# A change to a kernel

A Trainium2 kernel in raw Bass. Each change is traced through the code before it is run; then its result is given, and at the end why.

## The inputs

From the reference program:

~~~python
kernel_name = 'mk_xattn_ffn_d1_seqx_r2_d04c1f'
~~~

The reference program's inputs, by name, type and shape:

~~~text
x: float32 [8, 512, 512]
ctx_1024: float32 [8, 77, 512]
mask_BxSxS2_bk1: bool [8, 512, 77]
L0_xattn_W_merge: float32 [512, 512]
L0_xattn_b_merge: float32 [512]
L0_ffn_sim_matrix: float32 [512, 16]
L0_ffn_gates: float32 [16]
L0_ffn_q_proj: float32 [16, 512, 64]
L0_ffn_k_proj: float32 [16, 512, 64]
L0_ffn_v_proj: float32 [16, 512, 64]
L0_ffn_o_proj: float32 [16, 64, 512]
~~~

## The kernel

This version passes the check below. Parts that the changes do not touch are left out, as marked.

~~~python
from contextlib import ExitStack
import concourse.bass as bass
from concourse import mybir
ALU = mybir.AluOpType
ACT = mybir.ActivationFunctionType
AX = mybir.AxisListType
F32 = mybir.dt.float32
F32R = mybir.dt.float32r
U8 = mybir.dt.uint8
U32 = mybir.dt.uint32
P = 128
NEG_INF = -1.0e9
CAUSAL_FILL = -1.0e30
LN_EPS = 1e-5
NORM_FLOOR = 1e-12
HEAD_SCALE = 0.125
LEAD = 17
LATE_QK = 2
QK_T_AT = ({15: 0, 18: 1, 31: 2, 34: 3},
           {15: 0, 18: 1, 26: 2, 32: 3})
SCORES_AT = ({18: 0, 20: 1, 34: 2, 36: 3},
             {18: 0, 20: 1, 28: 2, 33: 3})
INVERT_AT = ({19: 0, 21: 1, 35: 2, 37: 3},
            {19: 0, 21: 1, 29: 2, 34: 3})
PROBS_T_AT = ({21: 0, 23: 1, 37: 2, 39: 3},
              {21: 0, 23: 1, 30: 2, 34: 3})
SCALE_AT = ({20: 0, 22: 1, 36: 2, 38: 3}, {20: 0, 22: 1, 30: 2, 34: 3})
GATES_T_AT = {11: 0, 29: 1}
SPREAD_SLOT = 16
SPREAD_1_SLOT = 3
LAST_SPREAD_AT = {31: (0, 1), 34: (2,), 36: (3,)}
VALUES_AT = ({25: 0, 41: 1}, {25: 0, 35: 1})
MIX_AT = ({26: (0, 0), 27: (0, 1), 28: (0, 2), 29: (0, 3),
# ... lines 34 to 36 left out
MIX_LO_AT = tuple({k + 1: job for k, job in at.items()} for at in MIX_AT)
PROJECT_AT = ({k + 2: job + ((0, 1),) for k, job in MIX_AT[0].items()},
# ... lines 39 to 41 left out
STORE_Y_AT = ({31: 0, 33: 1, 47: 2, 48: 3}, {38: 0, 39: 1, 47: 2, 48: 3})
Y_AT = ({31: 0, 32: 1, 47: 2, 48: 3},
        {38: 0, 39: 1, 41: 2, 42: 3})
GATES_1_SLOT, GATES_3_SLOT = 0, 1
ADD_AT = {0: (), 1: (0, 1), 2: (2,), 3: (3,), 4: (4,), 5: (5,), 6: (6,), 7: (7,)}
SUM_SLOT, NORM_SLOT, H_T_SLOT = 2, 4, 6
X1_HIGH_SLOT, X1_MOMENTS_SLOT, X1_SCORE_SLOT, X1_INV_SLOT, X1_LOW_SLOT = 2, 3, 4, 5, 6
SLICE_SLOT = 6
G_AT = {17: 0, 19: 1, 21: 2, 23: 3}
G_OUT_AT = 24
CENTRE_AT, CTX_T_AT = 21, {22: (0,), 23: (2,)}
X1_LEAD = 5
CTX_1_SLOT, SCORE_4_SLOT, ATT_4_SLOT = 1, 3, 4
WO_AT = {9 + 2 * n: n for n in range(8)}
WO_LOAD_AT = {5: 0, 11: 1}
RESID_SLOT = 25
class Seq:
    def __init__(self):
        self.base, self.k, self.static = 0, 0, 0
    def step(self):
        self.k += 1
        return self.base + self.k
    def now(self):
        return self.base + self.k
    def bank(self):
        return (self.static + self.k - 1) % 2
    def enter(self, turn, per):
        assert per % 2 == 0
        self.first = self.base + self.k
        self.base, self.static, self.k = self.first + per * turn, self.first, 0
    def leave(self, per, turns):
        assert self.k == per, (self.k, per)
        self.base = self.static = self.first + per * turns
        self.k = 0
def products(a, b):
    return ((a[0], b[0]), (a[0], b[1]), (a[1], b[0]))
def cross_attention_then_experts_kernel(nc, x, x_t, ctx_in, mask, merge_t, bias, sim, gates, w_qkv, w_o, out):
    B, S, D = x.shape
    C = ctx_in.shape[1]
    E = sim.shape[1]
    DH = w_qkv.shape[2] // E // 3
    TILES = S // P
    KC = D // P
    Q3 = 3 * DH
    PW = 2 * Q3
    PAIRS = E // 2
    SLOTS = TILES * PAIRS
    OC = E * DH // P
    CP = C + 1
    N_TILES = B * TILES
    W_COLS = w_qkv.shape[1] * w_qkv.shape[2]
    assert TILES == 4 and KC == 4 and PAIRS == 8 and DH == 64 and SLOTS == 32 and B == 8 and CP % 2 == 0
    x2_dram = nc.dram_tensor("x2_scratch", (B, S, D), F32, kind="Internal").ap()
    gates_dram = nc.dram_tensor("gates_scratch", (B, 2, E, 2 * P), F32, kind="Internal").ap()
    merge_dram = nc.dram_tensor("merge_scratch", (TILES, 2, P, D), F32, kind="Internal").ap()
    whole = ExitStack()
    with whole:
        def sb(name, shape, dt=F32):
            return whole.enter_context(nc.sbuf_tensor(name, shape, dt))
        def ps(name):
            return whole.enter_context(nc.psum_tensor(name, [P, 512], F32))
        def sem(name):
            return whole.enter_context(nc.semaphore(name))
        def pair(name, shape):
            return (sb(name + "_hi", shape, F32R), sb(name + "_lo", shape, F32R))
        W_CHUNK = E + W_COLS // KC
        with ExitStack() as under:
            def raw(name, shape):
                return under.enter_context(nc.sbuf_tensor(name, shape, F32))
# ... lines 111 to 116 left out
            XT = [raw(f"XT{p}", [P, D]) for p in range(2)]
# ... lines 118 to 121 left out
        V = pair("V", [P, TILES, 2, DH])
# ... lines 123 to 126 left out
        W_raw = W_raw[:].rearrange("p (c n) -> p c n", c=KC)
        Wv = [w[:].rearrange("p (c n) -> p c n", c=KC) for w in Wqkv]
        simn = [w[:, :, 0:E] for w in Wv]
        G = (sb("G_hi", [CP, D], F32R), G_lo_over)
# ... lines 131 to 135 left out
        neg_sig = sb("neg_sig", [P, E])
        neg_half = sb("neg_half", [P, TILES])
        eps = sb("eps", [P, 1])
        ctxT = sb("ctxT", [P, KC, 2, CP], F32R)
        MASK = sb("MASK", [P, X1_LEAD, C], U8)
        limit = [sb(f"limit{p}", [P, C]) for p in range(2)]
        sc = [sb(f"sc{p}", [P, C]) for p in range(2)]
# ... lines 143 to 148 left out
        x1_scale = [sb(f"x1_scale{p}", [P, 1]) for p in range(2)]
# ... lines 150 to 154 left out
        H = sb("H", [P, D])
        hT = [(sb(f"hT{p}_hi", [P, D], F32R), hT_lo_over[p]) for p in range(2)]
# ... lines 157 to 167 left out
        RW = sb("RW", [P, TILES, E])
# ... lines 169 to 189 left out
        xt_first = [XT[0][:], XT[1][:], probs[0][:], probs[1][:], spare_wo[:, 4, :]]
        x1_parts = [hT[n % 2] for n in range(TILES)] + [[part[:, 0:D] for part in probsT_all]]
# ... lines 192 to 194 left out
        sim_f = scratch[0][:, 0:KC * E].rearrange("p (c e) -> p c e", c=KC)
        sim_sq = scratch[0][:, KC * E:2 * KC * E].rearrange("p (c e) -> p c e", c=KC)
        sim_ss, sim_rn, gate_e, half_e = [scratch[0][:, (2 * KC + n) * E:(2 * KC + n + 1) * E] for n in range(4)]
        ones_f, causal_f = scratch[1][:, 0:P], scratch[1][:, P:2 * P]
        psQ = [ps(f"psQ{k}") for k in range(4)]
        psT = [ps(f"psT{k}") for k in range(2)]
        psM = ps("psM")
# ... lines 202 to 204 left out
        ld_xt = [sem(f"ld_xt{n}") for n in range(X1_LEAD)]
# ... lines 206 to 215 left out
        sim_squared, sim_summed, sim_floored = sem("sim_squared"), sem("sim_summed"), sem("sim_floored")
        sim_rooted, sim_normed, sim_hi = sem("sim_rooted"), sem("sim_normed"), sem("sim_hi")
        sim_lo = sem("sim_lo")
        w_hi, w_lo = sem("w_hi"), sem("w_lo")
# ... lines 220 to 223 left out
        x1_var_ready, x1_scale_ready = sem("x1_var_ready"), sem("x1_scale_ready")
        limit_ready = sem("limit_ready")
# ... lines 226 to 234 left out
        pow_done, norm_done = sem("pow_done"), sem("norm_done")
        h_ready = sem("h_ready")
        moved, moved_hi, moved_lo = sem("moved"), sem("moved_hi"), sem("moved_lo")
# ... lines 238 to 249 left out
        own_done = sem("own_done")
        MOVES, HIS, OWN_STEPS = 24, 14, 4 * (3 + 5) + 4
        LOOP = B - 4
        PLACED = 32
        def bodies(eng, body, seqs):
            body(0, True, False)
            body(1, True, True)
            with eng.Fori(0, LOOP) as n:
                for s, per in seqs:
                    s.enter(n, per)
                body(n + 2, True, True)
                for s, per in seqs:
                    s.leave(per, LOOP)
            body(B - 2, True, True)
            body(B - 1, True, True)
            body(B, False, True)
        def is_first(b):
            return isinstance(b, int) and b == 0
        def live(n, limit_n):
            return not isinstance(n, int) or n < limit_n
        def job_lists(k, b, qkv, lead):
            j, g = divmod(k, PAIRS)
            prepare = qkv and live(TILES * b + j + 1, N_TILES)
            cross = qkv and live(TILES * b + j + X1_LEAD, N_TILES)
            own = k >= LEAD
            return j, g, prepare, cross, (qkv if own else lead), (b if own else b - 1)
        def first_col(g):
            return E if g == 0 else 0
        def last_batch(ab):
            return isinstance(ab, int) and ab == B - 1
        def job(places, k, b):
            own = k >= LEAD
            at = places[last_batch(b if own else b - 1)]
            return at.get(k if own else SLOTS + k)
        def tile_copies(k, b, qkv, lead):
            late = k <= LATE_QK
            if not (lead if late else qkv):
                return None
            return QK_T_AT[last_batch(b - 1 if late else b)].get(SLOTS + k if late else k)
        def bank_jobs(k, b, qkv, lead):
            j, g, prepare, cross, attn, ab = job_lists(k, b, qkv, lead)
            return (["probs"] * (attn and job(PROBS_T_AT, k, b) is not None)
                    + ["ctx"] * (2 * (is_first(b) and k == CTX_1_SLOT))
                    + ["score"] * (is_first(b) and k == SCORE_4_SLOT)
                    + ["sum"] * (prepare and g == SUM_SLOT)
                    + ["score"] * (cross and g == X1_SCORE_SLOT)
                    + ["h"] * (prepare and g == H_T_SLOT)
                    + ["qk"] * (tile_copies(k, b, qkv, lead) is not None)
                    + ["gates"] * (qkv and k in GATES_T_AT)
                    + ["ctx"] * (qkv and k in CTX_T_AT and live(b + 2, B)))
        def score_bank(i, ab):
            return psQ[0] if i == 3 and last_batch(ab) else psM
        def value_bank(h, ab):
            return psQ[1] if h == 1 and last_batch(ab) else psM
        def project_banks(h, ab):
            return (psQ[2], psQ[3]) if h == 1 and last_batch(ab) else (psO, psM)
        def place(i):
            return slice((1 - i % 2) * P, (2 - i % 2) * P)
        def keys_of(half, i):
            blocks = 2 * (i - i % 2) + 3
            return half.rearrange("p (s l) -> p s l", l=P)[:, 1 - i % 2:blocks:2, :]
        def v_twice(i):
            return nat[i % 2][:, 4 * DH:5 * DH].unsqueeze(1).broadcast_to([P, 2, DH])
        def w_cols(g):
            return slice(E + g * PW, E + (g + 1) * PW)
        def ctx_bank(bank):
            return bank[:, 0:2 * CP].rearrange("p (c k) -> p c k", c=2)[:, :, 0:C]
        def row(dram, t):
            return dram.rearrange("b (t p) d -> (b t) p d", p=P)[bass.ds(t, 1)].rearrange("a p d -> p (a d)")
        def turned(t):
            return x_t.rearrange("(t p) d -> t p d", p=P)[bass.ds(t, 1)].rearrange("a p d -> p (a d)")
        with nc.Block() as block:
# ... lines 322 to 335 left out
                def load_w(g):
                    sp.dma_start(W_raw[:, :, w_cols(g)], w_qkv[:, :, g * PW:(g + 1) * PW]).then_inc(ld_w[g], 16)
                def load_slice(b, j):
                    rows = ctx_in[bass.ds(b, 1), :, j * P:(j + 1) * P].rearrange("a c d -> c (a d)")
                    sp.dma_start(cs_raw[0:C, :], rows).then_inc(cs_in, 16)
                def keep_x2(t):
                    sp.wait_ge(stats_ready, t + 1)
                    sp.dma_start(row(x2_dram, t), X2[:]).then_inc(st_x2, 16)
                def load_x2(t):
                    sp.wait_ge(st_x2, 16 * t)
                    sp.wait_ge(h_ready, t)
                    sp.dma_start(X2[:], row(x, t)).then_inc(x2_in, 16)
                def load_x1(t1, q, h_moved):
                    sp.wait_ge(moved, h_moved)
                    sp.dma_start(H[:], row(x, t1)).then_inc(x1_in, 16)
                    sp.dma_start(MASK[:, q, :], row(mask, t1)).then_inc(x1_in, 16)
                def load_xt(t, p):
                    if isinstance(t, int) and t == 0:
                        sp.wait_ge(x1_max_ready, TILES)
                    else:
                        sp.wait_ge(qkv_summed, PAIRS * t)
                    sp.dma_start(XT[p][:], turned(t + X1_LEAD)).then_inc(xt_in, 16)
                def load_merge(n, q):
                    sp.wait_ge(G_part, TILES + n)
                    for part in range(2):
                        sp.dma_start(merge[part][:].bitcast(F32), merge_dram[q, part]).then_inc(merge_in, 16)
                def store_gates(b, h, gates_moved):
                    gate = gates_dram[bass.ds(b, 1), h].rearrange("a e l -> (a e) l")
                    sp.wait_ge(moved_lo, gates_moved)
                    sp.dma_start(gate, gatesT[:]).then_inc(st_gates, 16)
                def load_spread(b, h):
                    gate = gates_dram[bass.ds(b, 1), h].rearrange("a e l -> (a e) l")
                    half = 2 * b + h
                    parts = [gate[part:part + E - 1:2, :].partition_broadcast(DH) for part in range(2)]
                    if not is_first(b) or h:
                        sp.wait_ge(mix_lo, 4 * half)
                    sp.wait_ge(st_gates, 16 * half + 16)
                    for part in range(2):
                        sp.dma_start(spread[part * DH:(part + 1) * DH, :, :], parts[part]).then_inc(spread_in, 16)
                def load_last_spread(u):
                    sp.wait_ge(mix_lo, 8 * (B - 1) + u + 1)
                    sp.wait_ge(st_gates, 32 * B)
                    for part in range(2):
                        first_row = 4 * u + part
                        gate = gates_dram[B - 1, 1, first_row:first_row + 3:2, :].partition_broadcast(DH)
                        sp.dma_start(spread[part * DH:(part + 1) * DH, 2 * u:2 * u + 2, :], gate).then_inc(last_in[u], 16)
                def load_resid(b, i):
                    if not is_first(b) or i >= 2:
                        sp.wait_ge(y_out[i % 2], 16 * (2 * b + i // 2))
                    sp.dma_start(resid[i % 2][:], row(x2_dram, TILES * b + i)).then_inc(res_in[i % 2], 16)
                def store_y(b, i):
                    sp.wait_ge(y_ready, TILES * b + i + 1)
                    sp.dma_start(row(out, TILES * b + i), resid[i % 2][:]).then_inc(y_out[i % 2], 16)
# ... lines 389 to 413 left out
                def body(b, qkv, lead):
                    for k in range(SLOTS):
                        j, g, prepare, cross, attn, ab = job_lists(k, b, qkv, lead)
                        t = TILES * b + j
                        if cross and g == 0 and not (is_first(b) and j == 0):
                            load_xt(t, (j + 1) % 2)
                        for work in bank_jobs(k, b, qkv, lead):
                            n = moves.step()
                            if work == "gates":
                                gates_moved = n
                            if work == "h" and cross and live(t + X1_LEAD + 1, N_TILES):
                                load_x1(t + X1_LEAD + 1, (j + 2) % TILES, n)
                        if prepare and g == SUM_SLOT + 1:
                            keep_x2(t + 1)
                            if live(t + 2, N_TILES):
                                load_slice(b + (j + 2) // TILES, (j + 2) % TILES)
                            if j == 2 and live(b + 2, B):
                                sp.dma_start(ctx_raw[0:C, :], ctx_in[bass.ds(b + 2, 1)].rearrange(
                                    "b c d -> (b c) d")).then_inc(ctx_raw_in, 16)
                        if prepare and g == NORM_SLOT + 1 and live(t + 2, N_TILES):
                            load_x2(t + 2)
                        if is_first(b) and qkv and k in WO_LOAD_AT:
                            h = WO_LOAD_AT[k]
                            sp.dma_start(Wo_raw[:, h * OC // 2:(h + 1) * OC // 2, :],
                                         w_o[:, h * OC // 2:(h + 1) * OC // 2, :]).then_inc(ld_wo[h], 16)
                        if is_first(b) and qkv and k == 9:
                            sp.wait_ge(st_merge, 32 * TILES)
                            load_merge(0, 0)
                        if qkv and k - 1 in GATES_T_AT:
                            store_gates(b, GATES_T_AT[k - 1], gates_moved)
                        if qkv and k in G_AT:
                            n = TILES * b + G_AT[k] + 1
                            if live(n, N_TILES - TILES):
                                load_merge(n, (G_AT[k] + 1) % TILES)
                        if qkv and k == SPREAD_SLOT:
                            load_spread(b, 0)
                        if lead and qkv and k == SPREAD_1_SLOT:
                            load_spread(b - 1, 1)
                        if attn and last_batch(ab):
                            for u in LAST_SPREAD_AT.get(k if qkv else SLOTS + k, ()):
                                load_last_spread(u)
                        if attn and job(STORE_Y_AT, k, b) is not None:
                            store_y(ab, job(STORE_Y_AT, k, b))
                        if lead and k == (5 if qkv else 8):
                            load_resid(b - 1, 2)
                            load_resid(b - 1, 3)
                        if qkv and k == RESID_SLOT:
                            load_resid(b, 0)
                            load_resid(b, 1)
# ... lines 463 to 466 left out
            def _(pool):
# ... lines 468 to 475 left out
                def limits(t1, q, p):
                    pool.drain()
                    pool.tensor_scalar(room[:], MASK[:, q, :], -1.0, -3.0e38, ALU.add, ALU.mult)
                    pool.drain()
                    pool.tensor_scalar(limit[p][:], room[:], NEG_INF, None, ALU.add).then_inc(limit_ready, 1)
                def x1_power(t1, p):
                    pool.wait_ge(x1_var_ready, t1 + 1)
                    pool.tensor_tensor(x1_scale[p][:], x1_var[p][:], neg_half[:, 0:1], ALU.pow
                                       ).then_inc(x1_scale_ready, 1)
# ... lines 485 to 500 left out
                for n in range(TILES):
# ... lines 502 to 512 left out
                    if n == 1:
                        pool.wait_ge(ld_sim, 16)
                        pool.tensor_tensor(sim_sq, sim_f, sim_f, ALU.mult).then_inc(sim_squared, 1)
                        pool.wait_ge(bias_made, 1)
                        pool.tensor_tensor(bias_lo, bias_f, bias_hi.bitcast(F32), ALU.subtract).then_inc(bias_made, 1)
                pool.wait_ge(sim_floored, 1)
                pool.tensor_tensor(sim_rn, sim_ss, half_e, ALU.pow).then_inc(sim_rooted, 1)
# ... lines 520 to 524 left out
                def body(b, qkv, lead):
                    for k in range(SLOTS):
                        j, g, prepare, cross, attn, ab = job_lists(k, b, qkv, lead)
                        t = TILES * b + j
                        t1, p1 = t + X1_LEAD, (j + 1) % 2
                        if prepare and g == SUM_SLOT:
                            powers(t + 1, (j + 1) % 2)
                        if cross and g == X1_MOMENTS_SLOT:
                            pool.wait_ge(x1_in, 32 * (t1 - X1_LEAD + 1))
                            pool.wait_ge(x1_max_ready, t1 - 1)
                            x1_power(t1, p1)
                            limits(t1, (j + 1) % TILES, p1)
                bodies(pool, body, [])
            @block.scalar
            def _(act):
                moves = Seq()
                def centre(src, dump, n):
                    act.activation(dump, src, ACT.Copy, scale=-1.0 / D, accum_out=ctx_mean[:, 0:1]).then_inc(ctx_dumped, 1)
                    act.wait_ge(ctx_dumped, n + 1)
                    act.activation(src, src, ACT.Identity, bias=ctx_mean[:, 0:1]).then_inc(centred, 1)
                def copy_ctx(chunks=(0, 2)):
                    for c in chunks:
                        act.wait_ge(moved, moves.step())
                        act.activation(ctxT[:, c:c + 2, 0, 0:C], ctx_bank(psT[moves.bank()]), ACT.Copy
                                       ).then_inc(moved_hi, 1)
                def copy_rows(p):
                    act.wait_ge(moved, moves.step())
                    act.activation(hT[p][0][:], psT[moves.bank()][:], ACT.Copy).then_inc(moved_hi, 1)
                def turned_high(t1, p):
                    if isinstance(t1, int) and t1 < X1_LEAD:
                        act.wait_ge(ld_xt[t1], 16)
                        src = xt_first[t1]
                    else:
                        act.wait_ge(xt_in, 16 * (t1 - X1_LEAD + 1))
                        src = XT[p][:]
                    high = x1_parts[t1][0] if isinstance(t1, int) and t1 < X1_LEAD else hT[p][0]
                    act.activation(high[:, 0:D], src, ACT.Copy).then_inc(xt_hi, 1)
                def x1_exp(t1, p):
                    act.wait_ge(x1_max_ready, t1 + 1)
                    act.activation(sc[p][:], sc[p][:], ACT.Exp, bias=x1_max[p][:, 0:1], accum_out=x1_sum[p][:]
                                   ).then_inc(x1_exp_done, 1)
                def x1_high(t1, q, p, batch):
                    act.wait_ge(x1_inv_ready, t1 + 1)
                    if q == 0 and not is_first(batch):
                        act.wait_ge(G_part, TILES * batch)
                    act.activation(att[0][:, q, 0:C], sc[p][:], ACT.Copy, scale=x1_inv[p][:, 0:1]).then_inc(att_hi, 1)
                def slice_high(t):
                    act.wait_ge(cs_in, 16 * (t + 1))
                    act.activation(cs[0][0:C, :], cs_raw[0:C, :], ACT.Copy).then_inc(cs_hi, 1)
                def w_high(g):
                    act.wait_ge(ld_w[g], 16)
                    act.activation(Wv[0][:, :, w_cols(g)], W_raw[:, :, w_cols(g)], ACT.Copy).then_inc(w_hi, 1)
                def merge_high(n):
                    act.wait_ge(ld_merge[n], 16)
                    act.activation(merge_first[0][n], merge_raw[:, n, :], ACT.Copy).then_inc(merge_hi, 1)
                def G_high(n):
                    act.wait_ge(G_part, TILES * (n + 1))
                    act.activation(G[0][0:C, :], psO[0:C, :], ACT.Copy).then_inc(G_hi, 1)
                for n in range(TILES):
                    act.dma_start(xt_first[n], turned(n)).then_inc(ld_xt[n], 16)
                act.wait_ge(ld_ctx[0], 16)
                centre(ctx_first[0], centre_dump, 0)
                act.wait_ge(dve_init, 1)
                copy_ctx()
                turned_high(0, 0)
                turned_high(1, 1)
                act.wait_ge(ld_bias, 16)
                act.activation(bias_hi, bias_f, ACT.Copy).then_inc(bias_made, 1)
                moves.step()
                x1_exp(0, 0)
                turned_high(2, 0)
                x1_high(0, 0, 0, 0)
# ... lines 597 to 602 left out
                act.wait_ge(ld_gates, 16)
                act.activation(gate_e, gate_e, ACT.Exp, scale=-1.0).then_inc(gate_e_made, 1)
                moves.step()
                x1_exp(2, 0)
                merge_high(2)
                x1_high(2, 2, 0, 0)
                merge_high(3)
                w_high(0)
                moves.step()
                x1_exp(3, 1)
                x1_high(3, 3, 1, 0)
                slice_high(0)
                turned_high(TILES, 0)
                act.wait_ge(sim_normed, 1)
                act.activation(simn[0], sim_f, ACT.Copy).then_inc(sim_hi, 1)
                G_high(0)
                moves.step()
                w_high(1)
                act.wait_ge(ld_ctx[1], 16)
                centre(ctx_first[1], centre_dump, 1)
                w_high(2)
                copy_rows(0)
                slice_high(1)
                w_high(3)
                def body(b, qkv, lead):
# ... lines 628 to 719 left out
            def _(dve):
                own, moves, his = Seq(), Seq(), Seq()
                def link(ins):
                    ins.then_inc(own_done, 1)
                    dve.wait_ge(own_done, own.step())
                def lo(dst, cols, dst_hi, view=None):
                    moves.step()
                    bank = psT[moves.bank()]
                    src = bank[:, cols] if view is None else view(bank)
                    dve.wait_ge(moved_hi, his.step())
                    dve.tensor_tensor(dst, src, dst_hi.bitcast(F32), ALU.subtract).then_inc(moved_lo, 1)
                def low_rows(p):
                    lo(hT[p][1][:], slice(0, D), hT[p][0][:])
                def turned_low(t1, p):
                    dve.wait_ge(xt_hi, t1 + 1)
                    src = xt_first[t1] if isinstance(t1, int) and t1 < X1_LEAD else XT[p][:]
                    high, low = x1_parts[t1] if isinstance(t1, int) and t1 < X1_LEAD else hT[p]
                    dve.tensor_tensor(low[:, 0:D], src, high[:, 0:D].bitcast(F32), ALU.subtract).then_inc(xt_lo, 1)
                def low_ctx(chunks=(0, 2)):
                    for c in chunks:
                        lo(ctxT[:, c:c + 2, 1, 0:C], None, ctxT[:, c:c + 2, 0, 0:C], ctx_bank)
                def x1_moments(t1, p, tile):
                    dve.bn_stats(x1_stats[:], tile)
                    dve.drain()
                    dve.bn_aggr(x1_mv[:], x1_stats[:])
                    dve.drain()
                    if not isinstance(t1, int) or t1 >= 2:
                        dve.wait_ge(x1_scale_ready, t1 - 1)
                    dve.tensor_scalar(x1_var[p][:], x1_mv[:, 1:2], LN_EPS, float(D), ALU.add, ALU.mult
                                      ).then_inc(x1_var_ready, 1)
                def x1_limit(t1, p):
                    dve.wait_ge(moved, moves.step())
                    bank = psT[moves.bank()]
                    if isinstance(t1, int) and t1 < X1_LEAD:
                        dve.wait_ge(x1_scale_ready, t1 + 1)
                        dve.wait_ge(limit_ready, t1 + 1)
                        dve.scalar_tensor_tensor(out=sc[p][:], in0=bank[:, 0:C], scalar=x1_scale[p][:, 0:1],
                                                 in1=limit[p][:], op0=ALU.mult, op1=ALU.min).then_inc(moved_lo, 1)
                    else:
                        dve.tensor_copy(sc[p][:], bank[:, CP:CP + C])
                        dve.drain()
                        dve.tensor_tensor(sc[p][:], bank[:, 0:C], sc[p][:], ALU.add).then_inc(moved_lo, 1)
                        dve.drain()
                        dve.wait_ge(x1_scale_ready, t1 + 1)
                        dve.wait_ge(limit_ready, t1 + 1)
                        dve.scalar_tensor_tensor(out=sc[p][:], in0=sc[p][:], scalar=x1_scale[p][:, 0:1],
                                                 in1=limit[p][:], op0=ALU.mult, op1=ALU.min)
                    dve.drain()
                    dve.tensor_reduce(x1_max[p][:], sc[p][:], AX.X, ALU.max, negate=True).then_inc(x1_max_ready, 1)
                def x1_invert(t1, p):
                    dve.wait_ge(x1_exp_done, t1 + 1)
                    dve.reciprocal(x1_inv[p][:], x1_sum[p][:]).then_inc(x1_inv_ready, 1)
                def x1_low(t1, q, p):
                    dve.wait_ge(att_hi, t1 + 1)
                    dve.scalar_tensor_tensor(out=att[1][:, q, 0:C], in0=sc[p][:], scalar=x1_inv[p][:, 0:1],
                                             in1=att[0][:, q, 0:C].bitcast(F32), op0=ALU.mult, op1=ALU.subtract
                                             ).then_inc(att_lo, 1)
                def slice_low(t):
                    dve.wait_ge(cs_hi, t + 1)
                    dve.tensor_tensor(cs[1][0:C, :], cs_raw[0:C, :], cs[0][0:C, :].bitcast(F32), ALU.subtract
                                      ).then_inc(cs_lo, 1)
                def w_low(g):
                    dve.wait_ge(w_hi, g + 1)
                    cols = w_cols(g)
                    dve.tensor_tensor(Wv[1][:, :, cols], W_raw[:, :, cols], Wv[0][:, :, cols].bitcast(F32), ALU.subtract
                                      ).then_inc(w_lo, 1)
                def merge_low(n):
                    dve.wait_ge(merge_hi, n + 1)
                    dve.tensor_tensor(merge_first[1][n], merge_raw[:, n, :], merge_first[0][n].bitcast(F32), ALU.subtract
                                      ).then_inc(merge_lo, 1)
                def G_low(n):
                    dve.wait_ge(G_hi, n + 1)
                    dve.tensor_tensor(G[1][0:C, :], psO[0:C, :], G[0][0:C, :].bitcast(F32), ALU.subtract).then_inc(G_lo, 1)
                def add_x2(t):
                    n = moves.step()
                    dve.wait_ge(moved, n)
                    if t is not None:
                        dve.wait_ge(x2_in, 16 * t)
                    dve.tensor_tensor(X2[:], psT[moves.bank()][:], X2[:], ALU.add).then_inc(moved_lo, 1)
                    return n
                def row_stats(n):
                    dve.wait_ge(moved_lo, n)
                    dve.bn_stats(stats[:], X2[:])
                    dve.drain()
                    dve.bn_aggr(mv[:], stats[:]).then_inc(stats_ready, 1)
                def normalise(t, p):
                    dve.wait_ge(pow_done, t + 1)
                    dve.tensor_scalar(H[:], X2[:], mv[:, 0:1], pow_out[p][:, 0:1], ALU.subtract, ALU.mult
                                      ).then_inc(h_ready, 1)
                def read_logits(t, p):
                    dve.wait_ge(norm_done, t + 1)
                    dve.scalar_tensor_tensor(out=logit[:], in0=psQ[0][:, 0:E], scalar=pow_out[p][:, 1:2],
                                             in1=neg_sig[:], op0=ALU.mult, op1=ALU.add)
                    dve.drain()
                def gates_1(t):
                    link(dve.max(top[:], logit[:]))
                    dve.tensor_scalar(gate_bias[:], top[:, 0:1], -1.0, 0.0, ALU.mult, ALU.min).then_inc(gate_in_ready, 1)
                    dve.max_index(top_at[:], top[:], logit[:])
                    link(dve.tensor_scalar(none_open[:], top[:, 0:1], 0.0, -1.0, ALU.is_le, ALU.mult))
                    link(dve.tensor_scalar(spare[:], top_at[:, 0:2], -float(E), none_open[:, 0:1], ALU.add, ALU.mult))
                def gates_3(t, j):
                    dve.wait_ge(gate_exp_ready, t + 1)
                    link(dve.scalar_tensor_tensor(out=weight[:], in0=logit[:], scalar=0.0, in1=gate_exp[:],
                                                  op0=ALU.is_gt, op1=ALU.mult))
                    for n in range(2):
                        link(dve.scalar_tensor_tensor(out=weight[:], in0=rev[:], scalar=spare[:, n:n + 1], in1=weight[:],
                                                      op0=ALU.is_equal, op1=ALU.add))
                    link(dve.tensor_reduce(gate_sum[:], weight[:], AX.X, ALU.add))
                    link(dve.reciprocal(gate_inv[:], gate_sum[:]))
                    dve.tensor_scalar(RW[:, j, :], weight[:], gate_inv[:, 0:1], None, ALU.mult).then_inc(rw_ready, 1)
                def add_experts(b, j, g):
                    n = SLOTS * b + PAIRS * j + g
# ... lines 832 to 834 left out
                    for e in range(2):
                        src = psQ[g % 4][:, first_col(g) + e * Q3:first_col(g) + (e + 1) * Q3]
                        w = RW[:, j, 2 * g + e:2 * g + e + 1]
                        if g == 0:
                            dve.tensor_scalar(acc[e][:], src, w, None, ALU.mult).then_inc(expert_added, 1)
                        else:
                            dve.wait_ge(expert_added, 2 * n + e - 1)
                            dve.scalar_tensor_tensor(out=acc[e][:], in0=src, scalar=w, in1=acc[e][:],
                                                     op0=ALU.mult, op1=ALU.add).then_inc(expert_added, 1)
                dve.memset(ctxT[:].bitcast(F32), 0.0)
                for part in range(2):
# ... lines 846 to 864 left out
                x1_moments(3, 1, x_first[3])
                x1_invert(1, 1)
                turned_low(3, 1)
                x1_low(1, 1, 1)
                x1_limit(2, 0)
                merge_low(0)
                x1_invert(2, 0)
                merge_low(1)
                x1_low(2, 2, 0)
                dve.wait_ge(sim_summed, 1)
                dve.tensor_scalar(sim_ss, psM[:, 0:E], NORM_FLOOR ** 2, None, ALU.max).then_inc(sim_floored, 1)
                x1_limit(3, 1)
                merge_low(2)
                x1_invert(3, 1)
                merge_low(3)
                x1_low(3, 3, 1)
                slice_low(0)
                dve.wait_ge(ld_x[TILES], 32)
                x1_moments(TILES, 0, x_first[TILES])
                turned_low(TILES, 0)
                dve.wait_ge(sim_rooted, 1)
                for c in range(KC):
                    last = dve.tensor_tensor(sim_f[:, c, :], sim_f[:, c, :], sim_rn, ALU.mult)
                last.then_inc(sim_normed, 1)
                G_low(0)
                dve.wait_ge(gate_e_made, 1)
                link(dve.tensor_scalar(gate_e, gate_e, 1.0, None, ALU.add))
                link(dve.reciprocal(gate_e, gate_e))
                dve.tensor_scalar(neg_sig[:], gate_e, -1.0, None, ALU.mult)
                dve.wait_ge(sim_hi, 1)
                dve.tensor_tensor(simn[1], sim_f, simn[0].bitcast(F32), ALU.subtract).then_inc(sim_lo, 1)
                x2_moved = add_x2(None)
                row_stats(x2_moved)
                w_low(0)
                normalise(0, 0)
                w_low(1)
                low_rows(0)
                w_low(2)
                slice_low(1)
                w_low(3)
                def body(b, qkv, lead):
                    for k in range(SLOTS):
                        j, g, prepare, cross, attn, ab = job_lists(k, b, qkv, lead)
                        t = TILES * b + j
                        tp = j % 2
                        t1, p1, q1 = t + X1_LEAD, (j + 1) % 2, (j + 1) % TILES
                        if qkv and is_first(b) and k + 4 < PAIRS:
# ... lines 912 to 930 left out
                        if qkv and g == PAIRS - 1:
# ... lines 932 to 934 left out
                            dve.tensor_tensor(nat[tp][:, 0:4 * DH].rearrange("p (a r d) -> p a r d", a=2, r=2),
                                              qk_of[0], qk_of[1], ALU.add).then_inc(nat_ready, 1)
                            dve.tensor_tensor(nat[tp][:, 4 * DH:5 * DH], acc[0][:, 2 * DH:Q3], acc[1][:, 2 * DH:Q3],
                                              ALU.add).then_inc(nat_ready, 1)
                        if qkv and is_first(b) and k in WO_AT:
                            n = WO_AT[k]
                            dve.wait_ge(wo_hi, n + 1)
                            dve.tensor_tensor(Wo[1][:, n, :], Wo_raw[:, n, :], Wo[0][:, n, :].bitcast(F32),
                                              ALU.subtract).then_inc(wo_lo, 1)
                        if attn and job(Y_AT, k, b) is not None:
                            i = job(Y_AT, k, b)
# ... lines 946 to 977 left out
                        if n is not None:
# ... lines 979 to 987 left out
                            dve.tensor_tensor(V[1][:, n, :, :], v_twice(n), V[0][:, n, :, :].bitcast(F32),
                                              ALU.subtract).then_inc(v_lo, 1)
                        if qkv and k in GATES_T_AT:
                            n = 2 * b + GATES_T_AT[k]
                            dve.wait_ge(moved, moves.step())
                            if not is_first(b) or GATES_T_AT[k]:
                                dve.wait_ge(st_gates, 16 * n)
                            dve.tensor_copy(gatesT[:], psT[moves.bank()][0:E, 0:2 * P]).then_inc(moved_lo, 1)
                        if qkv and k in CTX_T_AT and live(b + 2, B):
                            low_ctx(CTX_T_AT[k])
# ... lines 998 to 1030 left out
            def _(pe):
                moves, his = Seq(), Seq()
                def next_bank(ready, value, has_high=True):
                    n = moves.step()
                    if has_high:
                        his.step()
                    if not isinstance(n, int) or n >= 3:
                        pe.wait_ge(moved_lo, n - 2)
                    pe.wait_ge(ready, value)
                    return psT[moves.bank()]
                def move_rows(tile, ready, value):
                    bank = next_bank(ready, value)
                    for c in range(KC):
                        last = pe.transpose(bank[:, c * P:(c + 1) * P], tile[:, c * P:(c + 1) * P], ident[:])
                    last.then_inc(moved, 1)
                def move_ctx(tile, n, chunks=(0, 2)):
                    for c in chunks:
                        bank = ctx_bank(next_bank(centred, n + 1))
                        for s in range(2):
                            last = pe.transpose(bank[:, s, :], tile[:, (c + s) * P:(c + s + 1) * P], ident[0:C, 0:C])
                        last.then_inc(moved, 1)
                def x1_score(t1, p):
                    bank = next_bank(xt_lo, t1 + 1, has_high=False)
                    apart = isinstance(t1, int) and t1 < X1_LEAD
                    for c in range(KC):
                        high, low = [part[:, c * P:(c + 1) * P] for part in (x1_parts[t1] if apart else hT[p])]
                        if apart:
                            for n, (a, w) in enumerate(products((high, low), (ctxT[:, c, 0, :], ctxT[:, c, 1, :]))):
                                last = pe.matmul(bank[:, 0:CP], a, w, start=(c == 0 and n == 0),
                                                 stop=(c == KC - 1 and n == 2))
                            continue
                        pe.matmul(bank[:, 0:2 * CP], high, ctxT[:, c, :, :].rearrange("p a k -> p (a k)"),
                                  start=(c == 0), stop=False, skip_group_check=True)
                        last = pe.matmul(bank[:, 0:CP], low, ctxT[:, c, 0, :], start=False, stop=(c == KC - 1),
                                         skip_group_check=True)
                    last.then_inc(moved, 1)
                def sum_G(q, chunk):
                    for n, (a, w) in enumerate(products(att, chunk)):
                        last = pe.matmul(psO[0:CP, :], a[:, q, :], w, start=(q == 0 and n == 0),
                                         stop=(q == TILES - 1 and n == 2))
                    last.then_inc(G_part, 1)
                def sum_x2(t, b):
                    pe.wait_ge(G_lo, b + 1)
                    bank = next_bank(cs_lo, t + 1, has_high=False)
                    for n, (a, w) in enumerate(products(cs, G)):
                        last = pe.matmul(bank[:], a[:], w[:], start=(n == 0), stop=(n == 2))
                    last.then_inc(moved, 1)
                pe.wait_ge(pool_init, 2)
                move_ctx(ctx_first[0], 0)
                for n in range(TILES):
                    x1_score(n, n % 2)
                    if n == 2:
                        pe.wait_ge(sim_squared, 1)
                        for c in range(KC):
                            last = pe.matmul(psM[:, 0:E], ones_f, sim_sq[:, c, :], start=(c == 0), stop=(c == KC - 1))
                        last.then_inc(sim_summed, 1)
                for q in range(TILES):
                    pe.wait_ge(merge_lo, q + 1)
                    pe.wait_ge(att_lo, q + 1)
                    sum_G(q, [part[q] for part in merge_first])
                pe.wait_ge(bias_placed, PLACED)
                sum_x2(0, 0)
                move_rows(H, h_ready, 1)
                since_h, since_qk = [0], [0]
                def body(b, qkv, lead):
                    qk_moved = {2: moves.now() - since_qk[0]}
                    probs_moved = {}
                    for k in range(SLOTS):
# ... lines 1099 to 1101 left out
                        if qkv:
                            n = SLOTS * b + k
                            if k == 0:
                                pe.wait_ge(moved_lo, moves.now() - since_h[0])
                            elif g == 0:
                                pe.wait_ge(moved_lo, h_moved)
                            if is_first(b) and k == 0:
                                pe.wait_ge(sim_lo, 1)
                            if is_first(b) and k < PAIRS:
                                pe.wait_ge(w_lo, k + 1)
                            if not isinstance(b, int) or n >= 4:
                                pe.wait_ge(expert_added, 2 * (n - 3))
                            for c in range(KC):
                                for m, (a, w) in enumerate(products(hT[tp], Wv)):
                                    last = pe.matmul(psQ[g % 4][:, 0:first_col(g) + PW], a[:, c * P:(c + 1) * P],
                                                     w[:, c, E + g * PW - first_col(g):E + (g + 1) * PW],
                                                     start=(c == 0 and m == 0), stop=(c == KC - 1 and m == 2))
                            last.then_inc(qkv_summed, 1)
                        if attn and job(PROBS_T_AT, k, b) is not None:
                            i = job(PROBS_T_AT, k, b)
                            bank = next_bank(probs_scaled, TILES * ab + i + 1)
                            for s in range(i + 1):
                                last = pe.transpose(bank[:, s * P:(s + 1) * P], probs[i % 2][:, s * P:(s + 1) * P],
                                                    ident[:])
                            last.then_inc(moved, 1)
                            probs_moved[i] = moves.now()
                        if qkv and is_first(b) and k == CTX_1_SLOT:
# ... lines 1129 to 1139 left out
                        if i is not None:
                            bank = next_bank(nat_ready, 2 * (TILES * (b - 1 if k <= LATE_QK else b) + i + 1))
                            for s in range(2):
                                last = pe.transpose(bank[:, s * P:(s + 1) * P], nat[i % 2][:, s * P:(s + 1) * P],
                                                    ident[:])
                            last.then_inc(moved, 1)
                            qk_moved[i], qk_count = moves.now(), moves.k
                        if qkv and k in GATES_T_AT:
                            h = GATES_T_AT[k]
                            bank = next_bank(rw_ready, TILES * b + 2 * h + 2, has_high=False)
                            for s in range(2):
                                last = pe.transpose(bank[0:E, place(s)], RW[:, 2 * h + s, :], ident[:])
                            last.then_inc(moved, 1)
                        if qkv and k in CTX_T_AT and live(b + 2, B):
                            move_ctx(ctx_raw[0:C, :], b + 2, CTX_T_AT[k])
# ... lines 1155 to 1224 left out
_OUTS = [((8, 512, 512), 'float32')]
def kernel(x, ctx_1024, mask_BxSxS2_bk1, L0_xattn_W_merge, L0_xattn_b_merge, L0_ffn_sim_matrix, L0_ffn_gates,
# ... lines 1227 to 1231 left out
    E, D, DH = L0_ffn_q_proj.shape
    def rows_on_partitions(w):
        return w.reshape(-1, 128, w.shape[-1]).transpose(1, 0, 2)
# ... lines 1235 to 1250 left out
    for name, a in laid.items():
        a = _np.ascontiguousarray(a)
        arrays[f"in_{name}"] = a
        args.append(nc.dram_tensor(f"in_{name}", a.shape, _mybir.dt.from_np(a.dtype), kind="ExternalInput").ap())
    for i, (shape, dtype) in enumerate(_OUTS):
        dt = _mybir.dt.from_np(_np.dtype(dtype))
        args.append(nc.dram_tensor(f"out_{i}", shape, dt, kind="ExternalOutput").ap())
# ... lines 1258 to 1261 left out
~~~

## The check

Each version is built for the chip and then run in the instruction-level simulator with its race detector on. The run must end, and the outputs must be finite and agree with the reference within bounds. A version can fail by a data race, a semaphore race, a deadlock, NaN or inf, wrong values, a read of memory that it has not written, or a refusal by the build. The simulator fills memory that was never written with NaN and refuses most reads of bytes that still belong to an earlier tile. The race detector takes semaphore waits and drains, with what follows from them, as order. Queue order serves between TensorE's matmuls and transposes, except in the row-tile case below; on another engine it does not order a compute instruction's write after an earlier compute instruction's read, whatever the distance. It also counts as data races, when nothing orders them, two engines on one PSUM bank and 32-partition quadrant, reads included; two matmuls from different row tiles of one tiling mode into one bank and quadrant; and two Pool instructions in which different Q7 cores both read or both write the same 16 partitions, the cores being counted from each operand's start partition. A wait on an engine's compute instruction covers its earlier compute instructions. Most reads of SBUF or PSUM bytes last written under another tensor's name are refused, padding included.

## Change 1, to the kernel above

~~~diff
--- before.py
+++ after.py
@@ -580,10 +580,11 @@
                 def G_high(n):
                     act.wait_ge(G_part, TILES * (n + 1))
                     act.activation(G[0][0:C, :], psO[0:C, :], ACT.Copy).then_inc(G_hi, 1)
-                for n in range(TILES):
-                    act.dma_start(xt_first[n], turned(n)).then_inc(ld_xt[n], 16)
+                act.dma_start(xt_first[0], turned(0)).then_inc(ld_xt[0], 16)
                 act.wait_ge(ld_ctx[0], 16)
                 centre(ctx_first[0], centre_dump, 0)
+                for n in range(1, TILES):
+                    act.dma_start(xt_first[n], turned(n)).then_inc(ld_xt[n], 16)
                 act.wait_ge(dve_init, 1)
                 copy_ctx()
                 turned_high(0, 0)
@@ -613,9 +614,9 @@
                 x1_high(3, 3, 1, 0)
                 slice_high(0)
                 turned_high(TILES, 0)
+                G_high(0)
                 act.wait_ge(sim_normed, 1)
                 act.activation(simn[0], sim_f, ACT.Copy).then_inc(sim_hi, 1)
-                G_high(0)
                 moves.step()
                 w_high(1)
                 act.wait_ge(ld_ctx[1], 16)
@@ -750,20 +751,14 @@
                 def x1_limit(t1, p):
                     dve.wait_ge(moved, moves.step())
                     bank = psT[moves.bank()]
-                    if isinstance(t1, int) and t1 < X1_LEAD:
-                        dve.wait_ge(x1_scale_ready, t1 + 1)
-                        dve.wait_ge(limit_ready, t1 + 1)
-                        dve.scalar_tensor_tensor(out=sc[p][:], in0=bank[:, 0:C], scalar=x1_scale[p][:, 0:1],
-                                                 in1=limit[p][:], op0=ALU.mult, op1=ALU.min).then_inc(moved_lo, 1)
-                    else:
-                        dve.tensor_copy(sc[p][:], bank[:, CP:CP + C])
-                        dve.drain()
-                        dve.tensor_tensor(sc[p][:], bank[:, 0:C], sc[p][:], ALU.add).then_inc(moved_lo, 1)
-                        dve.drain()
-                        dve.wait_ge(x1_scale_ready, t1 + 1)
-                        dve.wait_ge(limit_ready, t1 + 1)
-                        dve.scalar_tensor_tensor(out=sc[p][:], in0=sc[p][:], scalar=x1_scale[p][:, 0:1],
-                                                 in1=limit[p][:], op0=ALU.mult, op1=ALU.min)
+                    dve.tensor_copy(sc[p][:], bank[:, CP:CP + C])
+                    dve.drain()
+                    dve.tensor_tensor(sc[p][:], bank[:, 0:C], sc[p][:], ALU.add).then_inc(moved_lo, 1)
+                    dve.drain()
+                    dve.wait_ge(x1_scale_ready, t1 + 1)
+                    dve.wait_ge(limit_ready, t1 + 1)
+                    dve.scalar_tensor_tensor(out=sc[p][:], in0=sc[p][:], scalar=x1_scale[p][:, 0:1],
+                                             in1=limit[p][:], op0=ALU.mult, op1=ALU.min)
                     dve.drain()
                     dve.tensor_reduce(x1_max[p][:], sc[p][:], AX.X, ALU.max, negate=True).then_inc(x1_max_ready, 1)
                 def x1_invert(t1, p):
@@ -778,11 +773,14 @@
                     dve.wait_ge(cs_hi, t + 1)
                     dve.tensor_tensor(cs[1][0:C, :], cs_raw[0:C, :], cs[0][0:C, :].bitcast(F32), ALU.subtract
                                       ).then_inc(cs_lo, 1)
-                def w_low(g):
+                def w_low(g, half=None):
                     dve.wait_ge(w_hi, g + 1)
                     cols = w_cols(g)
-                    dve.tensor_tensor(Wv[1][:, :, cols], W_raw[:, :, cols], Wv[0][:, :, cols].bitcast(F32), ALU.subtract
-                                      ).then_inc(w_lo, 1)
+                    chunks = slice(0, KC) if half is None else slice(half * KC // 2, (half + 1) * KC // 2)
+                    last = dve.tensor_tensor(Wv[1][:, chunks, cols], W_raw[:, chunks, cols],
+                                             Wv[0][:, chunks, cols].bitcast(F32), ALU.subtract)
+                    if half != 0:
+                        last.then_inc(w_lo, 1)
                 def merge_low(n):
                     dve.wait_ge(merge_hi, n + 1)
                     dve.tensor_tensor(merge_first[1][n], merge_raw[:, n, :], merge_first[0][n].bitcast(F32), ALU.subtract
@@ -871,9 +869,9 @@
                 x1_invert(2, 0)
                 merge_low(1)
                 x1_low(2, 2, 0)
+                x1_limit(3, 1)
                 dve.wait_ge(sim_summed, 1)
                 dve.tensor_scalar(sim_ss, psM[:, 0:E], NORM_FLOOR ** 2, None, ALU.max).then_inc(sim_floored, 1)
-                x1_limit(3, 1)
                 merge_low(2)
                 x1_invert(3, 1)
                 merge_low(3)
@@ -882,24 +880,25 @@
                 dve.wait_ge(ld_x[TILES], 32)
                 x1_moments(TILES, 0, x_first[TILES])
                 turned_low(TILES, 0)
+                G_low(0)
+                w_low(0, 0)
+                x2_moved = add_x2(None)
+                row_stats(x2_moved)
                 dve.wait_ge(sim_rooted, 1)
                 for c in range(KC):
                     last = dve.tensor_tensor(sim_f[:, c, :], sim_f[:, c, :], sim_rn, ALU.mult)
                 last.then_inc(sim_normed, 1)
-                G_low(0)
+                w_low(0, 1)
+                normalise(0, 0)
+                dve.wait_ge(sim_hi, 1)
+                dve.tensor_tensor(simn[1], sim_f, simn[0].bitcast(F32), ALU.subtract).then_inc(sim_lo, 1)
+                w_low(1)
+                low_rows(0)
+                w_low(2)
                 dve.wait_ge(gate_e_made, 1)
                 link(dve.tensor_scalar(gate_e, gate_e, 1.0, None, ALU.add))
                 link(dve.reciprocal(gate_e, gate_e))
-                dve.tensor_scalar(neg_sig[:], gate_e, -1.0, None, ALU.mult)
-                dve.wait_ge(sim_hi, 1)
-                dve.tensor_tensor(simn[1], sim_f, simn[0].bitcast(F32), ALU.subtract).then_inc(sim_lo, 1)
-                x2_moved = add_x2(None)
-                row_stats(x2_moved)
-                w_low(0)
-                normalise(0, 0)
-                w_low(1)
-                low_rows(0)
-                w_low(2)
+                link(dve.tensor_scalar(neg_sig[:], gate_e, -1.0, None, ALU.mult))
                 slice_low(1)
                 w_low(3)
                 def body(b, qkv, lead):
@@ -1051,14 +1050,9 @@
                         last.then_inc(moved, 1)
                 def x1_score(t1, p):
                     bank = next_bank(xt_lo, t1 + 1, has_high=False)
-                    apart = isinstance(t1, int) and t1 < X1_LEAD
                     for c in range(KC):
-                        high, low = [part[:, c * P:(c + 1) * P] for part in (x1_parts[t1] if apart else hT[p])]
-                        if apart:
-                            for n, (a, w) in enumerate(products((high, low), (ctxT[:, c, 0, :], ctxT[:, c, 1, :]))):
-                                last = pe.matmul(bank[:, 0:CP], a, w, start=(c == 0 and n == 0),
-                                                 stop=(c == KC - 1 and n == 2))
-                            continue
+                        parts = x1_parts[t1] if isinstance(t1, int) and t1 < X1_LEAD else hT[p]
+                        high, low = [part[:, c * P:(c + 1) * P] for part in parts]
                         pe.matmul(bank[:, 0:2 * CP], high, ctxT[:, c, :, :].rearrange("p a k -> p (a k)"),
                                   start=(c == 0), stop=False, skip_group_check=True)
                         last = pe.matmul(bank[:, 0:CP], low, ctxT[:, c, 0, :], start=False, stop=(c == KC - 1),
@@ -1079,11 +1073,10 @@
                 move_ctx(ctx_first[0], 0)
                 for n in range(TILES):
                     x1_score(n, n % 2)
-                    if n == 2:
-                        pe.wait_ge(sim_squared, 1)
-                        for c in range(KC):
-                            last = pe.matmul(psM[:, 0:E], ones_f, sim_sq[:, c, :], start=(c == 0), stop=(c == KC - 1))
-                        last.then_inc(sim_summed, 1)
+                pe.wait_ge(sim_squared, 1)
+                for c in range(KC):
+                    last = pe.matmul(psM[:, 0:E], ones_f, sim_sq[:, c, :], start=(c == 0), stop=(c == KC - 1))
+                last.then_inc(sim_summed, 1)
                 for q in range(TILES):
                     pe.wait_ge(merge_lo, q + 1)
                     pe.wait_ge(att_lo, q + 1)
~~~

### Trace

1. The hunks, in order.
 - ACT: the DMAs for `xt_first[1..3]` are issued after `centre(ctx_first[0], ...)`. `ld_xt` is touched.
 - ACT: `G_high(0)` goes ahead of the `sim_normed` wait. psO, `G_hi` and `sim_hi` are touched.
 - DVE `x1_limit`: tiles 0..4 take the two-half form.
 - DVE `w_low`: optional half, with `w_lo` raised only when `half != 0`.
 - DVE: `x1_limit(3, 1)` goes ahead of the `sim_summed` wait.
 - DVE start-up: G_low, add_x2, row_stats, sim scaling, normalise and the `gate_e` chain are reordered, and `neg_sig` is linked.
 - PE `x1_score`: tiles 0..4 use a matmul of width `2 * CP` plus one of width `CP`.
 - PE: the psM sum for sim follows `x1_score(3)`.

2. DMA move. Can the later issue starve anyone? The DMAs now sit behind `act.wait_ge(ld_ctx[0], 16)` and the centring of context, which needs only `ctx_dumped` from ACT itself. `turned_high(n)` still waits `ld_xt[n]` at 16, one semaphore per tile. Where `ctx_first` and `centre_dump` live is in lines left out, so nothing is inferred about overlays.

3. PE values. Per chunk c the new code forms high*ctx_hi in columns 0:CP, high*ctx_lo in CP:2CP, then low*ctx_hi in 0:CP. Those are the three terms of `products`. Does the start flag lose a partial sum? The Trainium skill (PSUM page) says first_mm clears the bits of the whole bank over the written quadrants. Only c=0's wide matmul has `start`, and it is the first in that bank, so later writes to both halves accumulate. The output is [128, 2*CP] in one 512-column bank, where `ctx_bank` already lays out `2 * CP` columns. The lo columns reach DVE through `bank[:, CP:CP + C]`, and the hi columns are added. The value agrees up to rounding.

4. Are all of ctxT's bytes written before `x1_score(0)`? The old form read both `ctxT[:, c, 0, :]` and `ctxT[:, c, 1, :]`, padding column included, and `dve.memset(ctxT...)` covers the pad. Moves are ctx 1, 2; scores 3..6; sum_x2 7; move_rows 8. Score 0 waits `moved_lo` 1 and `xt_lo` 1. The reads and waits are the old ones, and DVE's calls up to `turned_low(0, 0)` are left out and unchanged. No new byte is read.

5. PSUM reuse under the new `x1_limit`. The copy reads the bank, a drain follows, then `tensor_tensor` reads it and raises `moved_lo`. Score n+2 waits for that count: move 5 waits 3, move 6 waits 4. The increment is attached to the last bank read, and the copy is an earlier DVE instruction. Each instruction has one PSUM input, which is legal. Tracker order closes at `pe.wait_ge(moved_lo, n - 2)`.

6. `sc[p]` is now written before the `x1_scale_ready` and `limit_ready` waits. Can it overtake old readers? For t1=3, sc[1] was read by ACT `x1_high(1)` and by DVE `x1_low(1, 1, 1)`. The latter waits `att_hi` 2, which settles ACT. The DVE read precedes `x1_limit(2, 0)`, whose drains stand before `x1_limit(3, 1)`. For t1=2, the tile-0 reader `x1_low(0, ...)` is not among the printed calls from `x1_moments(3, 1, ...)` onward, so it lies ahead of them, and `x1_moments` has two drains. Tiles 0 and 1 have no prior `sc` reader. Inside the function every step on `sc` is separated by `dve.drain()`. These drains order the write after the read, so no WAR hazard opens here.

7. The `limit[p]` and `x1_scale[p]` reads now follow `moved_lo`. Does anyone treat `moved_lo` as freeing them? Pool in the body waits `x1_max_ready`, raised by the reduce after a drain. The start-up wait on Pool is in lines left out.

8. sim sum moved. DVE reaches `sim_summed` after `x1_limit(3)`, needing `moved` 6. PE gives move 6 once `xt_lo` 4 (`turned_low(3, 1)`, earlier) and `moved_lo` 4 hold. Then PE waits `sim_squared`, which Pool raises at n==1, and writes psM. DVE reads psM behind `sim_summed`. There is no cycle, and psM has no other printed user at that time.

9. ACT/DVE/PE cycle check at start-up. ACT `G_high(0)` waits `G_part` 4: PE needs `merge_lo` 4 and `att_lo` 4, both earlier on DVE than G_low. DVE `G_low(0)` needs `G_hi` 1. `w_low(0, 0)` needs `w_hi` 1, raised by `w_high(0)` ahead of G_high. `add_x2(None)` needs `moved` 7: PE sum_x2 needs `G_lo` 1, `cs_lo` 1, `moved_lo` 5 and `bias_placed`. DVE then waits `sim_rooted`, which follows `sim_floored`, raised earlier. ACT gets `sim_normed` and raises `sim_hi`. `normalise(0, 0)` needs `pow_done` 1 from `stats_ready`, already raised; `powers` is left out, but neither producer waits on a later DVE step in printed code. `w_low(1)` needs `w_high(1)`, after `sim_hi` on ACT. `low_rows(0)` needs `copy_rows(0)`, which follows `w_high(2)` and `centre(ctx_first[1])`; PE's move 8 needs `h_ready` and `moved_lo` 6, met. The chain runs out with no loop.

10. Data order in the sim chain. The scaling writes `sim_f`, and DVE's `simn[1]` reads it after `wait_ge(sim_hi, 1)`, which rests on ACT's `sim_normed` wait. ACT reads `sim_f` after the same increment. PE's `wait_ge(sim_lo, 1)` still guards its first use.

11. `w_low` halves. KC=4: half 0 is chunks 0:2, half 1 is 2:4. Is `w_lo` short by one? Half 0 gives none, half 1 gives one, and groups 1..3 one each, so group 0 still makes `w_lo` 1. The wait on it covers half 0, an earlier DVE instruction. Half 0 now precedes `add_x2` on DVE, yet PE's psO writes and merge reads ended before `G_hi`; any overlay of `Wv[1]` is in left-out lines.

12. `gate_e` chain. The steps are linked, including `neg_sig`, so the read of `gate_e` finishes before DVE moves on. One extra `own.step()` occurs before the bodies. `enter` takes `self.first = self.base + self.k` and `leave` checks only steps inside a turn, so `OWN_STEPS` stays right. `neg_sig` is complete before `read_logits`. Reuse of `scratch[0]` is not shown.

13. X2 and H. `row_stats` waits `moved_lo` 7, and `mv` reaches `normalise` by way of `pow_done`. `x1_moments(TILES, ...)` reads its tile before the drain that follows its bn_stats, so even a shared H would be ordered.

14. Weighing. No printed line yields a fault. The riskiest new access is the early `tensor_copy` into `sc[p]` for tiles 2 and 3, closed by the `dve.drain()` calls in `x1_moments(3)` and `x1_limit(2)`. The residual risk is unseen overlays of `scratch`, `Wv[1]` and `G_lo_over`. The forecast is that the version will pass.

Verdict before the run: it passes the check (chance of passing: 84 in 100).

### Result

The version passed the check.

## Why change 1 passed

A near version failed with a data race:

~~~text
RaceCondition: Single-core race (core 0)
READ(neg_sig) without proper synchronization with prior op WRITE(neg_sig) which is DVE instruction #75, but this READ is only synchronized with DVE instructions through #74.
Prior Instruction I-2158 : DVE TensorScalarPtr wait:S[own_done]>=2 out=[dt.float32@neg_sig_set:[[16, 128], [1, 16]]] in=[dt.float32@spread_set+160:[[2048, 128], [1, 16]], -1] op0=AluOpType.mult reverse0=False op1=AluOpType.bypass reverse1=False apply_transpose=False is_tensor_scalar_addr=False is_scalar_tensor_tensor=False is_tensor_tensor_scan=False negate_second_output=False 
[cut]
~~~

From that version to this one:

~~~diff
--- before.py
+++ after.py
@@ -899,5 +899,5 @@
                 link(dve.tensor_scalar(gate_e, gate_e, 1.0, None, ALU.add))
                 link(dve.reciprocal(gate_e, gate_e))
-                dve.tensor_scalar(neg_sig[:], gate_e, -1.0, None, ALU.mult)
+                link(dve.tensor_scalar(neg_sig[:], gate_e, -1.0, None, ALU.mult))
                 slice_low(1)
                 w_low(3)
~~~

The easiest place to break was `neg_sig`. Before the change, `dve.tensor_scalar(neg_sig[:], gate_e, ...)` stood ahead of `row_stats(x2_moved)`, whose wait for `moved_lo` and `dve.drain()` each ordered that write before any later DVE read of `neg_sig`. The change moves the chain behind `row_stats`. After it come only `slice_low(1)`, `w_low(3)` and the body. The waits in those two calls are on ACT's `cs_hi` and `w_hi`, and ACT raises both without having waited for that write or anything later on DVE, so they do not order DVE's own write.

The new `link(...)` replaces the lost drain. It adds the third start-up `own_done` increment, and DVE waits for 3 before going on.

The near version differs only in that `link`. Its message names the write of `neg_sig` as DVE instruction #75, with `wait:S[own_done]>=2`, and says the read is synchronized only through #74. That fits the two linked `gate_e` steps before it. The reader is cut from the message; likely it is `in1=neg_sig[:]` in `read_logits`.

The deciding rule is the check's and the message's: order comes from semaphore waits and drains, not from DVE queue order for a write and a later read. The Trainium skill's VectorE page also treats a same-engine read-after-write as needing a semaphore. It measures one intervening DVE op as removing the stale read, and three calls intervene here, so harm on a chip is doubtful and not run.

The trace in hindsight. The forecast was right. Step 12 decided it: the steps are linked "including `neg_sig`", so "`neg_sig` is complete before `read_logits`". It did not say why the link became necessary, namely that `row_stats` and its drain now come before the write, and step 14 ranked the `sc[p]` copy as riskier.

Recounted: start-up links 3; scores are moves 3 to 6; `sum_x2` is move 7 and waits `moved_lo` 5; `w_lo` still reaches 4 at start-up, before the body.

The pass settles, for the simulator, the doubts about overlays of `scratch`, `Wv[1]` and `G_lo_over`, and about the start-up waits in Pool. Steps 2, 4, 6, 7, 9, 11 and 12 rested partly on lines left out.

To carry over. When a DVE write is moved past a call that contains `dve.drain()`, look for the drain or wait that now orders its later DVE reader after it.
